# A change to a kernel

A Trainium2 kernel in raw Bass. Each change is traced through the code before it is run; then its result is given, and at the end why.

## The inputs

From the reference program:

~~~python
kernel_name = 'mk_cond_resid_d4_seqx_r8_8d15ba'
~~~

The reference program's inputs, by name, type and shape:

~~~text
x: float32 [128, 32, 128]
cond_1024: float32 [128, 128]
L0_cond_W_f: float32 [128, 128]
L0_cond_b_f: float32 [128]
L0_cond_W_i: float32 [128, 128]
L0_cond_b_i: float32 [128]
L0_cond_W_h: float32 [128, 128]
L0_cond_b_h: float32 [128]
L1_cond_W_router: float32 [8, 256]
L1_cond_router_bias: float32 [8]
L1_cond_s_w1: float32 [2, 256, 128]
L1_cond_s_w3: float32 [2, 256, 128]
L1_cond_s_w2: float32 [2, 128, 256]
L1_cond_r_w1: float32 [8, 128, 128]
L1_cond_r_w2: float32 [8, 128, 128]
L2_cond_weight: float32 [128, 128]
L3_cond_base_layer: float32 [128, 128]
L3_cond_w1: float32 [128, 128]
L3_cond_b1: float32 [128]
L3_cond_w2: float32 [128, 2048]
L3_cond_b2: float32 [2048]
L3_cond_ln_g: float32 [128]
L3_cond_ln_b: float32 [128]
~~~

## The kernel

This version passes the check below. Parts that the changes do not touch are left out, as marked.

~~~python
from contextlib import ExitStack
import concourse.bass as bass
from concourse import mybir
F32 = mybir.dt.float32
F32R = mybir.dt.float32r
ALU = mybir.AluOpType
ACT = mybir.ActivationFunctionType
AX_X = mybir.AxisListType.X
P = 128
B, S = 128, 32
N = B * S
NE, NS = 8, 4
RANK = 8
EPS = 1e-8
LN_EPS = 1e-5
GATE_EPS = 1e-9
BIG = 1e30
BANK = 512
TILES = ((0, 512), (512, 1024), (1536, 1024), (2560, 1024), (3584, 512))
NT = len(TILES)
T = 1024
TB = T // S
PAD = S + 1
NK = NS + NE
LAG = 3
NTT = N // P
GP = B // 16
V_BF, V_BI, V_BH, V_LNG, V_LNB, V_B1, V_B2 = 0, 1, 2, 3, 4, 5, 6
V_COLS = V_B2 + 2 * RANK
UP, SIDE, XUP, XDOWN, DOWN = 0, NS, 2 * NS, 2 * NS + NE, 2 * NS + 2 * NE
SPLIT_BLOCKS = 2 * NS + NE
SPLIT = (6, 7, 8, 9, 10)
W1C = (3 * NS + 2 * NE) * P
GATES_AT, MOD_AT, RANK_AT, LAST_AT = 2, 5, 7, 9
H_AT, XA_AT, XB_AT, XBT_AT = 3, 5, 6, 8
USES = ["f0", "i0", "c0", "f1", "i1", "ae", "logits0"]
for _t in range(NT):
    for _k in range(NK):
        if _k == GATES_AT:
            USES.append(f"gates{_t}")
        USES.append(f"z{_t}.{_k}")
        if _k < NS:
            USES.append(f"g{_t}.{_k}")
        if _k == 0 and _t + 1 < NT:
            USES.append(f"c{_t + 1}")
        if _t == 0:
            USES += {H_AT: ["h"], XA_AT: ["xa"], XB_AT: ["xb"], XBT_AT: ["xbT"]}.get(_k, [])
        else:
            USES += {MOD_AT: [f"mod{_t - 1}"], RANK_AT: [f"rank{_t - 1}"], LAST_AT: [f"last{_t - 1}"]}.get(_k, [])
    if _t + 1 < NT:
        USES.append(f"logits{_t + 1}")
    if _t + 2 < NT:
        USES += [f"f{_t + 2}", f"i{_t + 2}"]
USES += [f"mod{NT - 1}", f"rank{NT - 1}", f"last{NT - 1}"]
PAIRS = 3
PLACE = {name: (i % PAIRS, i // PAIRS) for i, name in enumerate(USES)}
def build(nc, xT, w0, w1, w2, w3, cond, condT, wr, vec, rbias, outT, gates_dram):
    with ExitStack() as ctx:
        def sb(name, shape, dt=F32):
            return ctx.enter_context(nc.sbuf_tensor(name, shape, dt))
        def sem(name):
            return ctx.enter_context(nc.semaphore(name))
        X = sb("X", [P, N])
        xs_hi = [sb(f"xs_hi{i}", [P, T], F32R) for i in range(2)]
        xs_lo = [sb(f"xs_lo{i}", [P, T], F32R) for i in range(2)]
        w1_hi = sb("w1_hi", [P, SPLIT_BLOCKS * P], F32R)
        w1_lo = sb("w1_lo", [P, SPLIT_BLOCKS * P], F32R)
        wd_sb = sb("wd_sb", [P, NK * P])
# ... lines 69 to 72 left out
        x0_lo = sb("x0_lo", [P, T], F32R)
        w0_hi = sb("w0_hi", [P, 3 * P], F32R)
        w0_lo = sb("w0_lo", [P, 3 * P], F32R)
        wd_hi = sb("wd_hi", [P, len(SPLIT) * P], F32R)
# ... lines 77 to 85 left out
        post = sb("post", [P, 3 * T])
        w0_sb = sb("w0_sb", [P, 3 * P])
        w2_sb = sb("w2_sb", [P, 2 * P])
        w3_sb = sb("w3_sb", [P, P + 2 * P * RANK])
        XA = sb("XA", [P, T])
        XBT = sb("XBT", [P, T])
# ... lines 92 to 101 left out
        BT = P // S
# ... lines 103 to 120 left out
        XB = um
        gate_rows = [g_rows[:, e, :] for e in range(6)] + [w3_sb[:, P + i * T:P + (i + 1) * T] for i in range(2)]
        assert B * RANK == T and SPLIT_BLOCKS * P <= 2 * T
        class Layer0:
            def __init__(self, t):
                n = TILES[t][1]
                self.nb, self.n, self.pn = n // S, n, n // S * PAD
                if t == 0:
                    rows = g_rows[:, :, :].rearrange("p a b -> p (a b)")
                    self.F, self.C = rows[:, 0:n], rows[:, n:2 * n]
                    self.G, self.Sum, self.fp, self.seeds = (rows[:, i * T:i * T + self.pn] for i in range(1, 5))
                else:
                    self.F, self.C = Fb[:, 0:n], Cb[:, 0:n]
                    self.G, self.Sum, self.fp, self.seeds = (b[:, 0:self.pn] for b in (Gb, Sb, fp, seeds))
                self.ones, self.mask = ones_R[:, 0:self.pn], mask_H[:, 0:n]
            def steps(self, padded):
                return padded.rearrange("p (b s) -> p b s", s=PAD)[:, :, 1:PAD]
        layer0 = [Layer0(t) for t in range(NT)]
        class Route:
            def __init__(self, t):
                nt = TILES[t][1] // P
                self.nt, self.w = nt, nt * NE
                self.S, self.SEL, self.OH1, self.OH2, self.TMP = (
                    route[:, i, 0:nt * NE].rearrange("p (t e) -> p t e", e=NE) for i in range(5))
                self.flat_S = route[:, 0, 0:nt * NE]
                self.by_e = route[:, 5, 0:nt * NE]
                self.out = self.by_e.rearrange("p (e t) -> p t e", e=NE)
                self.red = red[:, :, 0:nt]
        routes = [Route(t) for t in range(NT)]
        pair = [ctx.enter_context(nc.psum_tensor(f"pair{i}", [P, T], F32)) for i in range(PAIRS)]
        acc = ctx.enter_context(nc.psum_tensor("acc", [P, T], F32))
# ... lines 152 to 177 left out
        w0_rounded, w0_split, wd_rounded, wd_split = (
            sem("w0_rounded"), sem("w0_split"), sem("wd_rounded"), sem("wd_split"))
# ... lines 180 to 184 left out
        END = NT - 1
        END_N = TILES[END][1]
        END_PIECES = [(h, slice(h * END_N // 2, (h + 1) * END_N // 2)) for h in range(2)]
        def at(h):
            return slice(h * BANK, h * BANK + END_N // 2)
        def tile(buf, t):
            c0, n = TILES[t]
            return buf[:, c0:c0 + n]
        def by_batch(ap):
            return ap.rearrange("p (b s) -> p b s", s=S)
        def per_batch(tab, c0, n):
            return tab[:, c0 // S:(c0 + n) // S].unsqueeze(2).to_broadcast([P, n // S, S])
        def w1_of(i):
            return w1_hi[:, i * P:(i + 1) * P], w1_lo[:, i * P:(i + 1) * P]
        def w1_third(i):
            return slice(i * NE * P, (i + 1) * NE * P)
        def wait_filled(eng, name):
            s, n = PLACE[name]
            eng.wait_ge(filled[s], n + 1)
            return pair[s], drained[s]
        def wait_drained(eng, name):
            s, n = PLACE[name]
            eng.wait_ge(drained[s], n + 1)
        def take_pair(pe, name):
            s, n = PLACE[name]
            if n > 0:
                pe.wait_ge(drained[s], n)
            return pair[s], filled[s]
        def split_count(t, k):
            return (t - 1) * len(SPLIT) + SPLIT.index(k) + 1
        def split_before(t, k):
            c = split_count(t, k) - LAG - 1
            return (c // len(SPLIT) + 1, SPLIT[c % len(SPLIT)]) if c >= 0 else None
        block = ctx.enter_context(nc.Block())
        @block.sync
        def _(sp):
            sp.dma_start(w0_sb[:, :], w0).then_inc(w0_in, 16)
            sp.dma_start(condT_sb[:, :], condT).then_inc(small_in, 16)
            sp.dma_start(wr_sb[:, :], wr).then_inc(small_in, 16)
# ... lines 224 to 232 left out
            for t in range(NT):
                c0, n = TILES[t]
                at = gates_dram[NE * c0:NE * (c0 + n)]
                wait_drained(sp, f"gates{t}")
                sp.dma_start(at.rearrange("(r c) -> r c", c=P), gates_T[0:routes[t].w, :]).then_inc(gates_out, 16)
                sp.wait_ge(gates_out, 16 * (t + 1))
# ... lines 239 to 248 left out
            for h, c in END_PIECES:
                sp.wait_ge(end_y, h + 1)
                sp.dma_start(tile(outT, END)[:, c], y[:, c]).then_inc(y_out, 16)
            sp.wait_ge(y_out, 16 * (NT + 1))
        @block.gpsimd
        def _(pool):
# ... lines 255 to 268 left out
            def seed(t):
                l, b0 = layer0[t], TILES[t][0] // S
                nc.gpsimd.tensor_copy(l.seeds.rearrange("p (b s) -> p b s", s=PAD)[:, :, 0:1],
                                      condT_sb[:, b0:b0 + l.nb].unsqueeze(2)).then_inc(seeded, 1)
# ... lines 273 to 292 left out
            nc.gpsimd.affine_select(out=own[:, :, :], in_=own[:, :, :], compare_op=ALU.is_ge, fill=0.0,
                                    base=RANK - 1, pattern=[[RANK, 16], [0, S]],
                                    channel_multiplier=-1).then_inc(own_ready, 1)
            for t in range(2, NT):
                pool.wait_ge(init_scan, t)
                seed(t)
        @block.scalar
        def _(a):
            a.dma_start(tile(X, 0), tile(xT, 0)).then_inc(x_in[0], 16)
            a.dma_start(vec_sb[:, :], vec).then_inc(vec_in, 16)
            a.preload_act_table_set("sigmoid_and_others")
            a.wait_ge(vec_in, 16)
            a.wait_ge(const_step, 2)
            def gates(t):
                l = layer0[t]
                if t >= 2:
                    a.wait_ge(x1_ready, t)
                ps, read = wait_filled(a, f"f{t}")
                nc.scalar.activation(l.F, ps[:, 0:l.n], ACT.Sigmoid, bias=vec_sb[:, V_BF:V_BF + 1]).then_inc(read, 1)
                ps, read = wait_filled(a, f"i{t}")
                nc.scalar.activation(l.G[:, 0:l.n], ps[:, 0:l.n], ACT.Sigmoid,
                                     bias=vec_sb[:, V_BI:V_BI + 1]).then_inc(read, 1)
            def reciprocal(t):
                l = layer0[t]
                a.wait_ge(gate_sum, t + 1)
                nc.scalar.activation(l.Sum[:, 0:l.n], l.Sum[:, 0:l.n], ACT.Ln).then_inc(log_sum, 1)
                a.wait_ge(log_sum, t + 1)
                nc.scalar.activation(l.Sum[:, 0:l.n], l.Sum[:, 0:l.n], ACT.Exp, scale=-1.0).then_inc(recip_sum, 1)
            def add_eps(t):
                l = layer0[t]
                a.wait_ge(f_normed, t + 1)
                nc.scalar.activation(l.steps(l.fp), l.steps(l.fp), ACT.Identity,
                                     bias=eps_c[:, 0:1]).then_inc(f_padded, 1)
            def scores(t):
                ps, read = wait_filled(a, f"logits{t}")
                nc.scalar.activation(routes[t].flat_S, ps[:, 0:routes[t].w], ACT.Sigmoid).then_inc(read, 1)
            def store_gates(t):
                ps, read = wait_filled(a, f"gates{t}")
                if t > 0:
                    a.wait_ge(gates_out, 16 * t)
                nc.scalar.copy(gates_T[0:routes[t].w, :], ps[0:routes[t].w, 0:P]).then_inc(read, 1)
            def activate(t, k):
                n = TILES[t][1]
                ps, read = wait_filled(a, f"z{t}.{k}")
                old = (t, k - 4) if k >= 4 else (t - 1, k + NK - 4)
                if old[0] >= 1 and old[1] in SPLIT:
                    a.wait_ge(hid_lo, split_count(*old))
                elif old[0] >= 0:
                    a.wait_ge(chunk_done, old[0] * NK + old[1] + 1)
                nc.scalar.activation(act[:, k % 4, 0:n], ps[:, 0:n], ACT.Silu if k < NS else ACT.Gelu).then_inc(read, 1)
            def round_hidden(t, k):
                n = TILES[t][1]
                a.wait_ge(gated, t * NE + k - NS + 1)
                before = split_before(t, k)
                if before is not None:
                    a.wait_ge(chunk_done, before[0] * NK + before[1] + 1)
                i = (split_count(t, k) - 1) % LAG
                nc.scalar.copy(h_hi[:, i, 0:n], act[:, k % 4, 0:n]).then_inc(hid_hi, 1)
            def round_first_input(t):
                a.wait_ge(x_in[t], 16)
                if t > 2:
                    wait_filled(a, f"c{t - 1}")
                nc.scalar.copy(x0_hi[:, 0:TILES[t][1]], tile(X, t)).then_inc(x0_rounded, 1)
            def round_input(t):
                a.wait_ge(x1_ready, t + 1)
                if t >= 3:
                    wait_filled(a, f"z{t - 2}.{NK - 1}")
                nc.scalar.copy(xs_hi[t % 2][:, 0:TILES[t][1]], tile(X, t)).then_inc(x1_hi, 1)
            def round_w1(i):
                a.wait_ge(w1_in[i], 16)
                nc.scalar.copy(w1_hi[:, w1_third(i)], w1_raw[:, w1_third(i)]).then_inc(w1_rounded, 1)
            def generated(name, dst, col):
                ps, read = wait_filled(a, name)
                for r in range(RANK):
                    done = nc.scalar.activation(dst.rearrange("p (b r) -> p r b", r=RANK)[:, r, :],
                                                ps[:, r * B:(r + 1) * B], ACT.Identity,
                                                bias=vec_sb[:, col + r:col + r + 1])
                done.then_inc(read, 1)
            def output(t):
                n = TILES[t][1]
                ps, read = wait_filled(a, f"last{t}")
                nc.scalar.copy(y[:, 0:n], ps[:, 0:n]).then_inc(read, 1)
            gates(0)
            a.preload_act_table_set("natural_log_exp_and_others")
            reciprocal(0)
            a.wait_ge(ln_var, 1)
            nc.scalar.activation(rs[:, 0:1], mv[:, 1:2], ACT.Ln, bias=eps_c[:, 1:2]).then_inc(ln_log, 1)
            a.wait_ge(d_full, 1)
            nc.scalar.activation(dT[:, :], d_ps, ACT.Ln, bias=eps_c[:, 0:1]).then_inc(d_log, 1)
            add_eps(0)
            a.wait_ge(ln_log, 1)
            nc.scalar.activation(rs[:, 1:2], rs[:, 0:1], ACT.Exp, scale=-0.5).then_inc(ln_rs, 1)
            a.wait_ge(d_log, 1)
            nc.scalar.activation(dT[:, :], dT[:, :], ACT.Exp, scale=-0.5).then_inc(d_ready, 1)
            a.preload_act_table_set("sigmoid_and_others")
            gates(1)
            for t in range(NT):
                if t > 0:
                    a.preload_act_table_set("sigmoid_and_others")
                scores(t)
                if t > 0 and t + 1 < NT:
                    gates(t + 1)
                if t + 1 < NT:
                    a.preload_act_table_set("natural_log_exp_and_others")
                    reciprocal(t + 1)
                a.preload_act_table_set("silu_and_others")
                for k in range(NS):
                    activate(t, k)
                    if k == (2 if t == 0 else 1) and t + 1 < NT:
                        add_eps(t + 1)
                    if k == 2:
                        store_gates(t)
                a.preload_act_table_set("gelu_and_others")
                for k in range(NS, NK):
                    if t == 0 and k == 4:
                        ps, read = wait_filled(a, "h")
                        nc.scalar.activation(hT[:, :], ps[:, 0:B], ACT.Gelu,
                                             bias=vec_sb[:, V_B1:V_B1 + 1]).then_inc(read, 1)
                    activate(t, k)
                    if t > 0 and k - 1 in SPLIT:
                        round_hidden(t, k - 1)
                    if k == 6 and t + 2 < NT:
                        round_first_input(t + 2)
                    if t == 0:
                        if k == XA_AT:
                            generated("xa", XA[:, :], V_B2)
                        if k == XB_AT:
                            generated("xb", XB, V_B2 + RANK)
                        if k == XBT_AT:
                            ps, read = wait_filled(a, "xbT")
                            nc.scalar.copy(XBT[:, :], ps[:, :]).then_inc(read, 1)
                        if k in (7, 8):
                            round_w1(k - 7)
                        if k == 9:
                            nc.scalar.copy(w0_hi[:, :], w0_sb[:, :]).then_inc(w0_rounded, 1)
                        if k == 10:
                            a.wait_ge(wd_in, 16)
                            c = slice((SPLIT[0] - NS) * P, (SPLIT[-1] + 1 - NS) * P)
                            nc.scalar.copy(wd_hi[:, :], wd_sb[:, c]).then_inc(wd_rounded, 1)
                    if k == 8 and t + 1 < NT:
                        round_input(t + 1)
                    if k == LAST_AT + 1 and t > 0:
                        output(t - 1)
            ps = pair[PLACE[f"last{END}"][0]]
            for h, c in END_PIECES:
                a.wait_ge(end_last, h + 1)
                nc.scalar.copy(y[:, c], ps[:, at(h)]).then_inc(end_y, 1)
        @block.vector
        def _(v):
            v.wait_ge(ident_ready, 1)
            nc.vector.tensor_reduce(fourth[:, :], ident[:, :].rearrange("p (t q) -> p q t", q=BT), AX_X,
                                    ALU.add).then_inc(fourth_ready, 1)
            v.wait_ge(fourth_ready, 1)
            nc.vector.tensor_copy(quarter[:, :, :],
                                  fourth[:, :].unsqueeze(2).to_broadcast([P, BT, S])).then_inc(cl_spread, 1)
            def modulation():
                v.wait_ge(small_in, 16 * 2)
                v.wait_ge(w2_in, 16)
                nc.vector.tensor_scalar(ysT[:, :], condT_sb[:, :], float(P) ** -0.5, None, ALU.mult).then_inc(mod_in, 1)
                nc.vector.tensor_tensor(wsq[:, :], w2_sb[:, 0:P], w2_sb[:, 0:P], ALU.mult).then_inc(mod_in, 1)
                nc.vector.tensor_tensor(w2_sb[:, P:2 * P], w2_sb[:, P:2 * P], ident[:, :], ALU.add).then_inc(w2_ready, 1)
                v.wait_ge(mod_in, 1)
                nc.vector.tensor_tensor(ysq[:, :], ysT[:, :], ysT[:, :], ALU.mult).then_inc(mod_in, 1)
                v.wait_ge(cond_in, 16)
                nc.vector.bn_stats(st6[:, :], cond_sb[:, :]).then_inc(ln_stats, 1)
                v.wait_ge(ln_stats, 1)
                nc.vector.bn_aggr(mv[:, :], st6[:, :]).then_inc(ln_var, 1)
            def sum_gates(t):
                l = layer0[t]
                wait_drained(v, f"f{t}")
                wait_drained(v, f"i{t}")
                nc.vector.scalar_tensor_tensor(out=l.Sum[:, 0:l.n], in0=l.F, scalar=EPS, in1=l.G[:, 0:l.n],
                                               op0=ALU.add, op1=ALU.add).then_inc(gate_sum, 1)
            def candidate(t):
                l = layer0[t]
                ps, read = wait_filled(v, f"c{t}")
                wait_drained(v, f"i{t}")
                nc.vector.scalar_tensor_tensor(out=l.C, in0=ps[:, 0:l.n], scalar=vec_sb[:, V_BH:V_BH + 1],
                                               in1=l.G[:, 0:l.n], op0=ALU.add, op1=ALU.mult).then_inc(read, 1)
            def normalise(t):
                l = layer0[t]
                v.wait_ge(recip_sum, t + 1)
                nc.vector.tensor_tensor(l.steps(l.fp), by_batch(l.F), by_batch(l.Sum[:, 0:l.n]),
                                        ALU.mult).then_inc(f_normed, 1)
                wait_drained(v, f"c{t}")
                nc.vector.tensor_tensor(l.C, l.C, l.Sum[:, 0:l.n], ALU.mult).then_inc(info, 1)
            def scan_initial(t):
                l = layer0[t]
                v.wait_ge(f_padded, t + 1)
                v.wait_ge(seeded, t + 1)
                v.wait_ge(info, t + 1)
                nc.vector.tensor_tensor_scan(l.Sum, l.fp, l.seeds, 0.0, ALU.mult, ALU.add).then_inc(init_scan, 1)
            def scan_scaling(t):
                l = layer0[t]
                nc.vector.tensor_tensor_scan(l.G[:, ::-1], l.fp[:, ::-1], l.ones[:, ::-1], 1.0, ALU.mult,
                                             ALU.add).then_inc(scaling, 1)
            def add_initial(t):
                l = layer0[t]
                v.wait_ge(init_scan, t + 1)
                nc.vector.tensor_tensor(by_batch(tile(X, t)), by_batch(tile(X, t)), l.steps(l.Sum),
                                        ALU.add).then_inc(x_initial, 1)
            def weigh(t):
                l = layer0[t]
                v.wait_ge(scaling, t + 1)
                nc.vector.tensor_tensor(by_batch(l.C), by_batch(l.C), l.steps(l.G), ALU.mult).then_inc(weighed, 1)
            def accumulate(t):
                l = layer0[t]
                v.wait_ge(weighed, t + 1)
                nc.vector.tensor_tensor_scan(l.F, l.mask, l.C, 0.0, ALU.mult, ALU.add).then_inc(hidden, 1)
            def first_residual(t):
                l = layer0[t]
                v.wait_ge(hidden, t + 1)
                v.wait_ge(x_initial, t + 1)
                nc.vector.tensor_tensor(tile(X, t), tile(X, t), l.F, ALU.add).then_inc(x1_ready, 1)
            def split_input(t):
                n = TILES[t][1]
                v.wait_ge(x1_hi, t)
                nc.vector.tensor_tensor(xs_lo[t % 2][:, 0:n], tile(X, t), xs_hi[t % 2][:, 0:n].bitcast(F32),
                                        ALU.subtract).then_inc(x1_lo, 1)
            def split_w1(i):
                v.wait_ge(w1_rounded, i + 1)
                c = w1_third(i)
                nc.vector.tensor_tensor(w1_lo[:, c], w1_raw[:, c], w1_hi[:, c].bitcast(F32),
                                        ALU.subtract).then_inc(w1_split, 1)
            steps = [0]
            def link(ins):
                beside(ins)
                v.wait_ge(route_step, steps[0])
            def beside(ins):
                steps[0] += 1
                ins.then_inc(route_step, 1)
            def over_e(r, m):
                return m.unsqueeze(2).to_broadcast([P, r.nt, NE])
            def each_t(r, m):
                return m.unsqueeze(1).to_broadcast([P, r.nt, NE])
            def best(r, one_hot, m, f):
                link(nc.vector.tensor_reduce(m, r.SEL, AX_X, ALU.max))
                link(nc.vector.tensor_tensor(one_hot, r.SEL, over_e(r, m), ALU.is_equal))
                link(nc.vector.tensor_tensor(one_hot, one_hot, each_t(r, rank_e[:, :]), ALU.mult))
                link(nc.vector.tensor_reduce(f, one_hot, AX_X, ALU.max))
                link(nc.vector.tensor_tensor(one_hot, one_hot, over_e(r, f), ALU.is_equal))
            def route_first(t):
                r = routes[t]
                wait_drained(v, f"logits{t}")
                link(nc.vector.tensor_tensor(r.SEL, r.S, each_t(r, rb_sb[:, :]), ALU.add))
                best(r, r.OH1, r.red[:, 0, :], r.red[:, 1, :])
            def route_second(t):
                r = routes[t]
                link(nc.vector.scalar_tensor_tensor(out=r.SEL, in0=r.OH1, scalar=-BIG, in1=r.SEL,
                                                    op0=ALU.mult, op1=ALU.add))
                best(r, r.OH2, r.red[:, 2, :], r.red[:, 3, :])
            def route_gates(t):
                r = routes[t]
                total, share, half = r.red[:, 4, :], r.red[:, 5, :], r.red[:, 0, :]
                link(nc.vector.tensor_tensor(r.OH1, r.OH1, r.OH2, ALU.add))
                link(nc.vector.tensor_tensor(r.TMP, r.S, r.OH1, ALU.mult))
                link(nc.vector.tensor_reduce(total, r.TMP, AX_X, ALU.add))
                beside(nc.vector.tensor_scalar(half, total, GATE_EPS, 0.5, ALU.is_le, ALU.mult))
                link(nc.vector.tensor_scalar(share, total, GATE_EPS, None, ALU.add))
                link(nc.vector.reciprocal(share, share))
                link(nc.vector.scalar_tensor_tensor(out=share, in0=total, scalar=GATE_EPS, in1=share,
                                                    op0=ALU.is_gt, op1=ALU.mult))
                beside(nc.vector.tensor_tensor(r.TMP, r.TMP, over_e(r, share), ALU.mult))
                link(nc.vector.tensor_tensor(r.OH1, r.OH1, over_e(r, half), ALU.mult))
                if t > 0:
                    wait_filled(v, f"gates{t - 1}")
                nc.vector.tensor_tensor(r.out, r.TMP, r.OH1, ALU.add).then_inc(gates_made, 1)
            def multiply(t, k):
                n = TILES[t][1]
                wait_drained(v, f"z{t}.{k}")
                h = act[:, k % 4, 0:n]
                if k >= NS:
                    e = k - NS
                    v.wait_ge(gates_in[e], 16 * (t + 1))
                    nc.vector.tensor_tensor(h, h, gate_rows[e][:, 0:n], ALU.mult).then_inc(gated, 1)
                    return
                ps, read = wait_filled(v, f"g{t}.{k}")
                nc.vector.scalar_tensor_tensor(out=h, in0=ps[:, 0:n], scalar=0.5, in1=h, op0=ALU.mult,
                                               op1=ALU.mult).then_inc(read, 1)
            def split_hidden(t, k):
                n = TILES[t][1]
                c = split_count(t, k)
                i = (c - 1) % LAG
                v.wait_ge(hid_hi, c)
                nc.vector.tensor_tensor(h_lo[:, i, 0:n], act[:, k % 4, 0:n], h_hi[:, i, 0:n].bitcast(F32),
                                        ALU.subtract).then_inc(hid_lo, 1)
            def split_first_input(t):
                n = TILES[t][1]
                v.wait_ge(x0_rounded, t - 1)
                nc.vector.tensor_tensor(x0_lo[:, 0:n], tile(X, t), x0_hi[:, 0:n].bitcast(F32),
                                        ALU.subtract).then_inc(x0_split, 1)
            def second_residual(t):
                c0, n = TILES[t]
                v.wait_ge(chunk_done, (t + 1) * NK)
                if t > 0:
                    wait_filled(v, f"last{t - 1}")
                nc.vector.scalar_tensor_tensor(out=x2[:, 0:n], in0=acc[:, 0:n], scalar=0.25, in1=tile(X, t),
                                               op0=ALU.mult, op1=ALU.add).then_inc(x2_ready, 1)
                v.wait_ge(x2_ready, t + 1)
                nc.vector.tensor_tensor(by_batch(xm[:, 0:n]), by_batch(x2[:, 0:n]), per_batch(ysT, c0, n),
                                        ALU.mult).then_inc(xm_ready, 1)
            def third_residual(t):
                c0, n = TILES[t]
                if t == 0:
                    v.wait_ge(d_ready, 1)
                ps, read = wait_filled(v, f"mod{t}")
                nc.vector.tensor_tensor(by_batch(x3[:, 0:n]), by_batch(ps[:, 0:n]), per_batch(dT, c0, n),
                                        ALU.mult).then_inc(read, 1)
                wait_drained(v, f"mod{t}")
                nc.vector.tensor_tensor(x3[:, 0:n], x3[:, 0:n], x2[:, 0:n], ALU.add).then_inc(x3_ready, 1)
            def mask_rank(t):
                n = TILES[t][1]
                if t == 0:
                    v.wait_ge(own_ready, 3)
                else:
                    v.wait_ge(y_out, 16 * t)
                ps, read = wait_filled(v, f"rank{t}")
                nc.vector.tensor_tensor(um[:, 0:n].rearrange("p (g n) -> p g n", n=BANK),
                                        ps[:, 0:n].rearrange("p (g n) -> p g n", n=BANK),
                                        own[:, :, :].rearrange("p b s -> p (b s)").unsqueeze(1)
                                        .to_broadcast([P, n // BANK, BANK]), ALU.mult).then_inc(read, 1)
            sum_gates(0)
            modulation()
            candidate(0)
            v.wait_ge(tile_mask, 3)
            v.wait_ge(cl_full, 1)
# ... lines 619 to 622 left out
            normalise(0)
            scan_initial(0)
            v.wait_ge(scan_consts, 16)
            scan_scaling(0)
            add_initial(0)
            weigh(0)
            v.wait_ge(ln_rs, 1)
            nc.vector.tensor_scalar(xn[:, :], cond_sb[:, :], mv[:, 0:1], rs[:, 1:2], ALU.subtract,
                                    ALU.mult).then_inc(ln_out, 1)
            accumulate(0)
            first_residual(0)
            ps, read = wait_filled(v, "ae")
            nc.vector.tensor_scalar(aeT[:, :], ps[:, 0:B], vec_sb[:, V_LNG:V_LNG + 1], vec_sb[:, V_LNB:V_LNB + 1],
                                    ALU.mult, ALU.add).then_inc(read, 1)
            sum_gates(1)
            v.wait_ge(rbias_in, 16)
            for t in range(NT):
                more = t + 1 < NT
                route_first(t)
                route_second(t)
                if t > 0 and more:
                    sum_gates(t + 1)
                route_gates(t)
                if t > 0 and more:
                    candidate(t + 1)
                    normalise(t + 1)
                for k in range(NK):
                    multiply(t, k)
                    if t > 0 and k - 1 in SPLIT:
                        split_hidden(t, k - 1)
                    if t == 1 and k == 5:
                        v.wait_ge(wd_rounded, 1)
                        c = slice((SPLIT[0] - NS) * P, (SPLIT[-1] + 1 - NS) * P)
                        nc.vector.tensor_tensor(wd_lo[:, :], wd_sb[:, c], wd_hi[:, :].bitcast(F32),
                                                ALU.subtract).then_inc(wd_split, 1)
                    if t == 0 and k == 10:
                        v.wait_ge(w0_rounded, 1)
                        nc.vector.tensor_tensor(w0_lo[:, :], w0_sb[:, :], w0_hi[:, :].bitcast(F32),
                                                ALU.subtract).then_inc(w0_split, 1)
                    if k == 8 and t + 2 < NT:
                        split_first_input(t + 2)
                    if t > 0:
                        if k == 0:
                            second_residual(t - 1)
                        if k == MOD_AT + 1:
                            third_residual(t - 1)
                        if k == RANK_AT + 1:
                            mask_rank(t - 1)
                    if t == 0:
                        if k == 0:
                            candidate(1)
                        if k == 1:
                            normalise(1)
                        if k == 3:
                            scan_initial(1)
                        if k == 4:
                            scan_scaling(1)
                        if k == 5:
                            add_initial(1)
                            weigh(1)
                        if k == 6:
                            accumulate(1)
                        if k == 7:
                            first_residual(1)
                        if k == 9:
                            split_input(1)
                        if k in (9, 10):
                            split_w1(k - 9)
                    elif more:
                        if k == 1:
                            scan_initial(t + 1)
                        if k == 2:
                            scan_scaling(t + 1)
                        if k == 3:
                            add_initial(t + 1)
                        if k == 4:
                            weigh(t + 1)
                        if k == 5:
                            accumulate(t + 1)
                        if k == 7:
                            first_residual(t + 1)
                        if k == 9:
                            split_input(t + 1)
            c0, n = TILES[END]
            for h, c in END_PIECES:
                p0, pn = c0 + c.start, c.stop - c.start
                v.wait_ge(chunk_done, NT * NK)
                wait_filled(v, f"last{END - 1}")
                nc.vector.scalar_tensor_tensor(out=x2[:, c], in0=acc[:, c], scalar=0.25, in1=tile(X, END)[:, c],
                                               op0=ALU.mult, op1=ALU.add).then_inc(end_x2, 1)
                v.wait_ge(end_x2, h + 1)
                nc.vector.tensor_tensor(by_batch(xm[:, c]), by_batch(x2[:, c]), per_batch(ysT, p0, pn),
                                        ALU.mult).then_inc(end_xm, 1)
            ps = pair[PLACE[f"mod{END}"][0]]
            for h, c in END_PIECES:
                p0, pn = c0 + c.start, c.stop - c.start
                v.wait_ge(end_mod, h + 1)
                nc.vector.tensor_tensor(by_batch(x3[:, c]), by_batch(ps[:, at(h)]), per_batch(dT, p0, pn),
                                        ALU.mult).then_inc(end_mul, 1)
# ... lines 722 to 730 left out
        def _(pe):
            def pieces(n):
                return [slice(i, i + BANK) for i in range(0, n, BANK)]
            def split_product(ps, w_hi, w_lo, x_hi, x_lo, n, first=True, last=True, before_lo=None):
                for w, x in ((w_hi, x_hi), (w_lo, x_hi), (w_hi, x_lo)):
                    if x is x_lo and before_lo is not None:
                        before_lo()
                    for c in pieces(n):
                        mm = nc.tensor.matmul(ps[:, c], w, x[:, c], start=first and w is w_hi and x is x_hi,
                                              stop=last and x is x_lo)
                return mm
            def whole_product(ps, w, x, n, first=True, last=True):
                for c in pieces(n):
                    mm = nc.tensor.matmul(ps[:, c], w, x[:, c], start=first, stop=last)
                return mm
            def project(t, m):
                ps, full = take_pair(pe, f"{'fic'[m]}{t}")
                pe.wait_ge(x_in[t], 16)
                c = slice(m * P, (m + 1) * P)
                if t < 2:
                    whole_product(ps, w0_sb[:, c], tile(X, t), TILES[t][1]).then_inc(full, 1)
                else:
                    pe.wait_ge(w0_split, 1)
                    pe.wait_ge(x0_split, t - 1)
                    split_product(ps, w0_hi[:, c], w0_lo[:, c], x0_hi, x0_lo, TILES[t][1]).then_inc(full, 1)
            def logits(t):
                r = routes[t]
                t0 = TILES[t][0] // P
                ps, full = take_pair(pe, f"logits{t}")
                nc.tensor.matmul(ps[:, 0:r.w], quarter[:, :, :].rearrange("p q s -> p (q s)"),
                                 cl_sb[:, t0:t0 + r.nt, :].rearrange("p t e -> p (t e)"), start=True, stop=False)
                pe.wait_ge(x1_ready, t + 1)
                for i in range(r.nt):
                    mm = nc.tensor.matmul(ps[:, i * NE:(i + 1) * NE], X[:, (t0 + i) * P:(t0 + i + 1) * P],
                                          wr_sb[:, 0:NE], start=False, stop=(i == r.nt - 1))
                mm.then_inc(full, 1)
            def raw_of(i):
                return w1_raw[:, i * P:(i + 1) * P]
            def fill(t, k):
                n = TILES[t][1]
                up, side = (UP + k if k < NS else XUP + k - NS), SIDE + k
                ps, full = take_pair(pe, f"z{t}.{k}")
                if t == 0:
                    if k == 0:
                        pe.wait_ge(w1_in[0], 16)
                    if k == NS:
                        pe.wait_ge(w1_in[1], 16)
                    whole_product(ps, raw_of(up), tile(X, 0), n).then_inc(full, 1)
                else:
                    if k == 0:
                        pe.wait_ge(x1_hi, t)
                        pe.wait_ge(w1_split, 1)
                    if t == 1 and k == NS:
                        pe.wait_ge(w1_split, 2)
                    split_product(ps, *w1_of(up), xs_hi[t % 2], xs_lo[t % 2], n,
                                  before_lo=(lambda: pe.wait_ge(x1_lo, t)) if k == 0 else None).then_inc(full, 1)
                if k >= NS:
                    return
                ps, full = take_pair(pe, f"g{t}.{k}")
                if t == 0:
                    whole_product(ps, raw_of(side), tile(X, 0), n).then_inc(full, 1)
                else:
                    split_product(ps, *w1_of(side), xs_hi[t % 2], xs_lo[t % 2], n).then_inc(full, 1)
            def collect(t, k, half=None):
                n = TILES[t][1]
                first, last = k == 0, k == NK - 1
                if k < NS:
                    wait_drained(pe, f"g{t}.{k}")
                else:
                    pe.wait_ge(gated, t * NE + k - NS + 1)
                i = NE + k if k < NS else k - NS
                if t == 0 or k not in SPLIT:
                    mm = whole_product(acc, wd_sb[:, i * P:(i + 1) * P], act[:, k % 4, :], n, first, last)
                else:
                    count, w = split_count(t, k), slice(SPLIT.index(k) * P, (SPLIT.index(k) + 1) * P)
                    i = (count - 1) % LAG
                    pe.wait_ge(hid_hi, count)
                    if count == 1:
                        pe.wait_ge(wd_split, 1)
                    mm = split_product(acc, wd_hi[:, w], wd_lo[:, w], h_hi[:, i, :], h_lo[:, i, :], n, first, last,
                                       before_lo=lambda: pe.wait_ge(hid_lo, count))
                mm.then_inc(chunk_done, 1)
            def transpose_gates(t):
                r = routes[t]
                ps, full = take_pair(pe, f"gates{t}")
                pe.wait_ge(gates_made, t + 1)
                nc.tensor.transpose(ps[0:r.w, 0:P], r.by_e, ident[:, :]).then_inc(full, 1)
            def modulated(t):
                n = TILES[t][1]
                ps, full = take_pair(pe, f"mod{t}")
                pe.wait_ge(xm_ready, t + 1)
                whole_product(ps, w2_sb[:, 0:P], xm, n).then_inc(full, 1)
            def grouped(ps, w, x, c0, n, first=True, last=True):
                for c in pieces(n):
                    g = (c0 + c.start) // BANK
                    mm = nc.tensor.matmul(ps[:, c], w[:, g * P:(g + 1) * P], x[:, c], start=first, stop=last)
                return mm
            def rank_products(t):
                c0, n = TILES[t]
                ps, full = take_pair(pe, f"rank{t}")
                if t == 0:
                    wait_drained(pe, "xa")
                pe.wait_ge(x3_ready, t + 1)
                grouped(ps, XA, x3, c0, n).then_inc(full, 1)
            def last_products(t):
                c0, n = TILES[t]
                ps, full = take_pair(pe, f"last{t}")
                if t == 0:
                    pe.wait_ge(w2_ready, 1)
                    wait_drained(pe, "xbT")
                whole_product(ps, w2_sb[:, P:2 * P], x3, n, last=False)
                wait_drained(pe, f"rank{t}")
                grouped(ps, XBT, um, c0, n, first=False).then_inc(full, 1)
            def generate(i, name):
                ps, full = take_pair(pe, name)
                for r in range(RANK):
                    c = P + (i * RANK + r) * P
                    mm = nc.tensor.matmul(ps[:, r * B:(r + 1) * B], w3_sb[:, c:c + P], hT[:, :], start=True, stop=True)
                mm.then_inc(full, 1)
            pe.wait_ge(w0_in, 16)
            for m in range(3):
                project(0, m)
            pe.wait_ge(mod_in, 3)
            nc.tensor.matmul(d_ps, wsq[:, :], ysq[:, :], start=True, stop=True).then_inc(d_full, 1)
            pe.wait_ge(small_in, 16 * 2)
            nc.tensor.matmul(cl_ps, condT_sb[:, :], wr_sb[:, NE:2 * NE], start=True, stop=True).then_inc(cl_full, 1)
            for m in range(2):
                project(1, m)
            pe.wait_ge(ln_out, 1)
            pe.wait_ge(ident_ready, 1)
            ps, full = take_pair(pe, "ae")
            nc.tensor.transpose(ps[:, 0:P], xn[:, :], ident[:, :]).then_inc(full, 1)
            pe.wait_ge(cl_spread, 2)
            logits(0)
            pe.wait_ge(d_ready, 1)
            for t in range(NT):
                for k in range(NK):
                    if k == GATES_AT:
                        transpose_gates(t)
                    fill(t, k)
                    if k == 0:
                        if t + 1 < NT:
                            project(t + 1, 2)
                        if t > 0:
                            for i in range(NK - LAG, NK):
                                collect(t - 1, i)
                    if k >= LAG:
                        if k == LAG and t > 0:
                            pe.wait_ge(x2_ready, t)
                        if t == 0 and k == LAG:
                            pe.wait_ge(wd_in, 16)
                        collect(t, k - LAG)
                    if t == 0:
                        if k == H_AT:
                            wait_drained(pe, "ae")
                            pe.wait_ge(w3_in, 16)
                            ps, full = take_pair(pe, "h")
                            nc.tensor.matmul(ps[:, 0:B], w3_sb[:, 0:P], aeT[:, :], start=True,
                                             stop=True).then_inc(full, 1)
# ... lines 890 to 892 left out
                        if k == XB_AT:
                            generate(1, "xb")
                        if k == XBT_AT:
                            wait_drained(pe, "xb")
                            ps, full = take_pair(pe, "xbT")
                            for g in range(GP):
                                mm = nc.tensor.transpose(ps[:, g * P:(g + 1) * P], XB[:, g * P:(g + 1) * P], ident[:, :])
                            mm.then_inc(full, 1)
                    else:
                        if k == MOD_AT:
                            modulated(t - 1)
                        if k == RANK_AT:
                            rank_products(t - 1)
                        if k == LAST_AT:
                            last_products(t - 1)
                if t + 1 < NT:
                    logits(t + 1)
                if t + 2 < NT:
                    project(t + 2, 0)
                    project(t + 2, 1)
            c0, n = TILES[END]
            for k in range(NK - LAG, NK):
                collect(END, k)
            g = slice(c0 // BANK * P, (c0 // BANK + 1) * P)
            ps, _ = take_pair(pe, f"mod{END}")
            for h, c in END_PIECES:
                pe.wait_ge(end_xm, h + 1)
                nc.tensor.matmul(ps[:, at(h)], w2_sb[:, 0:P], xm[:, c], start=True, stop=True).then_inc(end_mod, 1)
            ps, _ = take_pair(pe, f"rank{END}")
            for h, c in END_PIECES:
                pe.wait_ge(end_x3, h + 1)
                nc.tensor.matmul(ps[:, at(h)], XA[:, g], x3[:, c], start=True, stop=True).then_inc(end_rank, 1)
            ps, _ = take_pair(pe, f"last{END}")
            for h, c in END_PIECES:
                nc.tensor.matmul(ps[:, at(h)], w2_sb[:, P:2 * P], x3[:, c], start=True, stop=False)
                pe.wait_ge(end_um, h + 1)
                nc.tensor.matmul(ps[:, at(h)], XBT[:, g], um[:, c], start=False, stop=True).then_inc(end_last, 1)
def kernel(x, cond_1024, L0_cond_W_f, L0_cond_b_f, L0_cond_W_i, L0_cond_b_i, L0_cond_W_h, L0_cond_b_h,
# ... lines 931 to 936 left out
    def a(v):
        return np.asarray(v)
    def blocks(w):
        return [w[i].T for i in range(w.shape[0])]
# ... lines 941 to 960 left out
    args = [nc.dram_tensor(name, v.shape, mybir.dt.from_np(v.dtype), kind="ExternalInput").ap()
            for name, v in arrays.items()]
    out = nc.dram_tensor("outT", (P, N), F32, kind="ExternalOutput").ap()
    gates_dram = nc.dram_tensor("gates_dram", (NE * N,), F32, kind="Internal").ap()
# ... lines 965 to 968 left out
~~~

## The check

Each version is built for the chip and then run in the instruction-level simulator with its race detector on. The run must end, and the outputs must be finite and agree with the reference within bounds. A version can fail by a data race, a semaphore race, a deadlock, NaN or inf, wrong values, a read of memory that it has not written, or a refusal by the build. The simulator fills memory that was never written with NaN and refuses most reads of bytes that still belong to an earlier tile.

## Change 1, to the kernel above

~~~diff
--- before.py
+++ after.py
@@ -31,7 +31,8 @@
 SPLIT_BLOCKS = 2 * NS + NE
 SPLIT = (6, 7, 8, 9, 10)
 W1C = (3 * NS + 2 * NE) * P
-GATES_AT, MOD_AT, RANK_AT, LAST_AT = 2, 5, 7, 9
+GATES_AT, MOD_AT, RANK_AT, LAST_AT = 1, 4, 6, 8
+SIGMOID_AT = 9
 H_AT, XA_AT, XB_AT, XBT_AT = 3, 5, 6, 8
 USES = ["f0", "i0", "c0", "f1", "i1", "ae", "logits0"]
 for _t in range(NT):
@@ -41,16 +42,18 @@
         USES.append(f"z{_t}.{_k}")
         if _k < NS:
             USES.append(f"g{_t}.{_k}")
-        if _k == 0 and _t + 1 < NT:
-            USES.append(f"c{_t + 1}")
+        if _t == 0 and _k == 0:
+            USES.append("c1")
         if _t == 0:
             USES += {H_AT: ["h"], XA_AT: ["xa"], XB_AT: ["xb"], XBT_AT: ["xbT"]}.get(_k, [])
         else:
             USES += {MOD_AT: [f"mod{_t - 1}"], RANK_AT: [f"rank{_t - 1}"], LAST_AT: [f"last{_t - 1}"]}.get(_k, [])
-    if _t + 1 < NT:
-        USES.append(f"logits{_t + 1}")
-    if _t + 2 < NT:
-        USES += [f"f{_t + 2}", f"i{_t + 2}"]
+        if _k == SIGMOID_AT and _t + 1 < NT:
+            USES.append(f"logits{_t + 1}")
+        if _k == SIGMOID_AT and _t + 2 < NT:
+            USES += [f"f{_t + 2}", f"i{_t + 2}"]
+        if _k == SIGMOID_AT + 1 and _t + 2 < NT:
+            USES.append(f"c{_t + 2}")
 USES += [f"mod{NT - 1}", f"rank{NT - 1}", f"last{NT - 1}"]
 PAIRS = 3
 PLACE = {name: (i % PAIRS, i // PAIRS) for i, name in enumerate(USES)}
@@ -386,12 +389,9 @@
             nc.scalar.activation(dT[:, :], dT[:, :], ACT.Exp, scale=-0.5).then_inc(d_ready, 1)
             a.preload_act_table_set("sigmoid_and_others")
             gates(1)
+            scores(0)
+            nc.scalar.copy(w0_hi[:, :], w0_sb[:, :]).then_inc(w0_rounded, 1)
             for t in range(NT):
-                if t > 0:
-                    a.preload_act_table_set("sigmoid_and_others")
-                scores(t)
-                if t > 0 and t + 1 < NT:
-                    gates(t + 1)
                 if t + 1 < NT:
                     a.preload_act_table_set("natural_log_exp_and_others")
                     reciprocal(t + 1)
@@ -423,16 +423,20 @@
                             nc.scalar.copy(XBT[:, :], ps[:, :]).then_inc(read, 1)
                         if k in (7, 8):
                             round_w1(k - 7)
-                        if k == 9:
-                            nc.scalar.copy(w0_hi[:, :], w0_sb[:, :]).then_inc(w0_rounded, 1)
                         if k == 10:
                             a.wait_ge(wd_in, 16)
                             c = slice((SPLIT[0] - NS) * P, (SPLIT[-1] + 1 - NS) * P)
                             nc.scalar.copy(wd_hi[:, :], wd_sb[:, c]).then_inc(wd_rounded, 1)
                     if k == 8 and t + 1 < NT:
                         round_input(t + 1)
-                    if k == LAST_AT + 1 and t > 0:
+                    if k == LAST_AT and t > 0:
                         output(t - 1)
+                    if k == SIGMOID_AT and t + 1 < NT:
+                        a.preload_act_table_set("sigmoid_and_others")
+                        scores(t + 1)
+                        if t + 2 < NT:
+                            gates(t + 2)
+                        a.preload_act_table_set("gelu_and_others")
             ps = pair[PLACE[f"last{END}"][0]]
             for h, c in END_PIECES:
                 a.wait_ge(end_last, h + 1)
@@ -588,6 +592,8 @@
                     wait_filled(v, f"last{t - 1}")
                 nc.vector.scalar_tensor_tensor(out=x2[:, 0:n], in0=acc[:, 0:n], scalar=0.25, in1=tile(X, t),
                                                op0=ALU.mult, op1=ALU.add).then_inc(x2_ready, 1)
+            def modulate(t):
+                c0, n = TILES[t]
                 v.wait_ge(x2_ready, t + 1)
                 nc.vector.tensor_tensor(by_batch(xm[:, 0:n]), by_batch(x2[:, 0:n]), per_batch(ysT, c0, n),
                                         ALU.mult).then_inc(xm_ready, 1)
@@ -636,15 +642,12 @@
                                     ALU.mult, ALU.add).then_inc(read, 1)
             sum_gates(1)
             v.wait_ge(rbias_in, 16)
+            route_first(0)
+            route_second(0)
+            route_gates(0)
             for t in range(NT):
                 more = t + 1 < NT
-                route_first(t)
-                route_second(t)
                 if t > 0 and more:
-                    sum_gates(t + 1)
-                route_gates(t)
-                if t > 0 and more:
-                    candidate(t + 1)
                     normalise(t + 1)
                 for k in range(NK):
                     multiply(t, k)
@@ -655,15 +658,15 @@
                         c = slice((SPLIT[0] - NS) * P, (SPLIT[-1] + 1 - NS) * P)
                         nc.vector.tensor_tensor(wd_lo[:, :], wd_sb[:, c], wd_hi[:, :].bitcast(F32),
                                                 ALU.subtract).then_inc(wd_split, 1)
-                    if t == 0 and k == 10:
+                    if t == 0 and k == 2:
                         v.wait_ge(w0_rounded, 1)
                         nc.vector.tensor_tensor(w0_lo[:, :], w0_sb[:, :], w0_hi[:, :].bitcast(F32),
                                                 ALU.subtract).then_inc(w0_split, 1)
-                    if k == 8 and t + 2 < NT:
-                        split_first_input(t + 2)
                     if t > 0:
                         if k == 0:
                             second_residual(t - 1)
+                        if k == 1:
+                            modulate(t - 1)
                         if k == MOD_AT + 1:
                             third_residual(t - 1)
                         if k == RANK_AT + 1:
@@ -673,36 +676,34 @@
                             candidate(1)
                         if k == 1:
                             normalise(1)
-                        if k == 3:
-                            scan_initial(1)
-                        if k == 4:
-                            scan_scaling(1)
-                        if k == 5:
-                            add_initial(1)
-                            weigh(1)
+                    if more:
+                        if k == (3 if t == 0 else 1):
+                            scan_initial(t + 1)
+                        if k == (4 if t == 0 else 2):
+                            scan_scaling(t + 1)
+                        if k == (5 if t == 0 else 3):
+                            add_initial(t + 1)
+                        if k == (5 if t == 0 else 4):
+                            weigh(t + 1)
                         if k == 6:
-                            accumulate(1)
-                        if k == 7:
-                            first_residual(1)
-                        if k == 9:
-                            split_input(1)
-                        if k in (9, 10):
-                            split_w1(k - 9)
-                    elif more:
-                        if k == 1:
-                            scan_initial(t + 1)
-                        if k == 2:
-                            scan_scaling(t + 1)
-                        if k == 3:
-                            add_initial(t + 1)
-                        if k == 4:
-                            weigh(t + 1)
-                        if k == 5:
                             accumulate(t + 1)
                         if k == 7:
                             first_residual(t + 1)
+                        if k == 8 and t + 2 < NT:
+                            split_first_input(t + 2)
                         if k == 9:
                             split_input(t + 1)
+                        if k == SIGMOID_AT + 1:
+                            route_first(t + 1)
+                            if t + 2 < NT:
+                                sum_gates(t + 2)
+                            route_second(t + 1)
+                        if k == SIGMOID_AT + 2:
+                            if t + 2 < NT:
+                                candidate(t + 2)
+                            route_gates(t + 1)
+                    if t == 0 and k in (9, 10):
+                        split_w1(k - 9)
             c0, n = TILES[END]
             for h, c in END_PIECES:
                 p0, pn = c0 + c.start, c.stop - c.start
@@ -869,9 +870,9 @@
                         transpose_gates(t)
                     fill(t, k)
                     if k == 0:
-                        if t + 1 < NT:
-                            project(t + 1, 2)
-                        if t > 0:
+                        if t == 0:
+                            project(1, 2)
+                        else:
                             for i in range(NK - LAG, NK):
                                 collect(t - 1, i)
                     if k >= LAG:
@@ -905,11 +906,14 @@
                             rank_products(t - 1)
                         if k == LAST_AT:
                             last_products(t - 1)
-                if t + 1 < NT:
-                    logits(t + 1)
-                if t + 2 < NT:
-                    project(t + 2, 0)
-                    project(t + 2, 1)
+                    if k == SIGMOID_AT:
+                        if t + 1 < NT:
+                            logits(t + 1)
+                        if t + 2 < NT:
+                            project(t + 2, 0)
+                            project(t + 2, 1)
+                    if k == SIGMOID_AT + 1 and t + 2 < NT:
+                        project(t + 2, 2)
             c0, n = TILES[END]
             for k in range(NK - LAG, NK):
                 collect(END, k)
~~~

### Trace

1. The diff, in order.
   - Constants: `GATES_AT, MOD_AT, RANK_AT, LAST_AT` go from 2, 5, 7, 9 to 1, 4, 6, 8, and `SIGMOID_AT = 9` is new.
   - `USES`: c1 stays after k=0 of tile 0. logits, f and i move to k=9 and later c's to k=10. This renumbers every PSUM pair slot through `PLACE`.
   - ACT prologue: `scores(0)` and the copy into `w0_hi` precede the loop, and the per-tile scores/gates head goes.
   - ACT loop: `output` moves to k=8. Scores and gates for later tiles come at k=9, with table preloads.
   - DVE: `modulate` is split out of `second_residual`. Routing of tile 0 precedes the loop and later routing sits at k=10 and 11. `w0_lo` is made at k=2. The scans are regrouped.
   - PE: project of c, logits, f and i move to match `USES`.

2. Slot numbering for the first uses. The list starts f0=0, i0=1, c0=2, f1=3, i1=4, ae=5, logits0=6. Tile 0 then appends z0.0=7, g0.0=8, c1=9. At k=1 `if _k == GATES_AT` puts gates0=10 ahead of z0.1=11 and g0.1=12. At k=2 come z0.2=13 and g0.2=14. With `PAIRS = 3`, slot 1 holds i0, i1, z0.0, gates0, z0.2 with n = 0, 1, 2, 3, 4.

3. Does PE issue in that same order? In the loop, `if k == GATES_AT: transpose_gates(t)` precedes `fill(t, k)`. `project(1, 2)` follows `fill(0, 0)`. So k=0 gives z0.0, g0.0, c1; k=1 gives gates0, z0.1, g0.1; k=2 gives z0.2, g0.2. At k=9 come z0.9, then logits1, f2, i2; at k=10 z0.10, then c2. For t=1, mod0 follows z1.4, rank0 follows z1.6 and last0 follows z1.8. The order agrees with `USES`, so each counter still names one use.

4. Does the prologue reach the loop? `scores(0)` waits for logits0, which needs x1_ready 1, cl_spread 2 and, for slot 0, f1 drained; `gates(1)` drains f1 just before. The DVE supplies x1_ready in `first_residual(0)` before its routing. `route_first(0)` waits for logits0 drained, given by `scores(0)`. `route_gates(0)` skips the t > 0 wait and gives gates_made 1. The new `w0_hi` copy reads `w0_sb` after ACT has seen f0 filled, and PE made f0 after `pe.wait_ge(w0_in, 16)`. This stretch completes as far as the printed lines show.

5. Who drains gates0, and when? The only increment is in `store_gates`: `nc.scalar.copy(gates_T[0:routes[t].w, :], ps[0:routes[t].w, 0:P]).then_inc(read, 1)`. The ACT loop over `range(NS)` still calls `activate(t, k)` first and then `if k == 2: store_gates(t)`. The diff moved the fill from k=2 to k=1 and left this call at k=2. Question: can z0.2 be filled before gates0 is drained?

6. Run PE by hand.
   - z0.0 waits drained[1] >= 2, met by i0 and i1.
   - g0.0 takes slot 2 after ae is read.
   - c1 takes slot 0 after logits0 is drained.
   - gates0 waits drained[1] >= 3, met when `activate(0, 0)` finishes, and gates_made 1.
   - z0.1 takes slot 2 and waits drained[2] >= 3, met by c0, ae and g0.0; the last comes from `multiply(0, 0)`.
   - g0.1 takes slot 0 and waits drained[0] >= 4, met once `candidate(1)` has read c1.
   - z0.2 is slot 1, n = 4, so `pe.wait_ge(drained[s], n)` asks drained[1] >= 4.
   Increments so far are i0, i1 and z0.0, one each: 3. The fourth can only be that of gates0.

7. Run ACT by hand. After `reciprocal(1)` come `activate(0, 0)` and `activate(0, 1)`; z0.1 is filled, so both go through. Then `activate(0, 2)` calls `wait_filled(a, "z0.2")`, which asks filled[1] >= 5. PE has raised filled[1] for i0, i1, z0.0 and gates0: 4. The fifth increment belongs to z0.2's last matmul, behind the PE wait of step 6. `store_gates(0)` lies behind this ACT wait in ACT's program.
   The circle closes: PE waits for ACT's gates copy, and ACT waits for PE's z0.2 before reaching that copy.

8. Can another engine break it? DVE passes `multiply(0, 1)` and `normalise(1)` (recip_sum 2 comes from `reciprocal(1)`). Then `multiply(0, 2)` waits for z0.2 drained, which is also behind ACT. SP sits at `wait_drained(sp, "gates0")` and increments no pair counter. Pool's printed lines touch none of the drained counters; the left-out lines there cannot move the ACT call. The Trainium skill's PSUM page says GpSimd has no PSUM access, so Pool could not evacuate the pair either. TensorE pulling weight loads ahead does not help: the skill's TensorE page keeps matmuls in program order.

9. Did the earlier constants avoid this? With gates0 placed at k=2, the next uses were z0.2, g0.2, then z0.3 on the same slot. `activate(0, 2)` needed only z0.2, so `store_gates` ran before z0.3 was required. Moving the use one k earlier makes z0.2 itself the third successor. The distance is three for every t, because two uses (z and g of k=1) lie between.

10. Remaining places, briefly. `modulate(t-1)` at k=1 raises xm_ready before `modulated` at PE k=4. `output(t-1)` at ACT k=8 drains last and `mask_rank` waits on y_out, as before. The k=10 routing pieces have their waits: `route_first(t+1)` waits logits drained, and `sum_gates(t+2)` waits f and i drained. `w0_lo` at k=2 comes after `w0_rounded`. All of these lie at or past the point where the queues stop, except the `w0_hi` copy, which step 4 covers.

11. Weighing. The cycle of steps 6 and 7 depends on fixed program order and exact counts, not on timing: drained[1] stays 3 against 4, and filled[1] stays 4 against 5. No printed access before it is unordered, and no operand is of a new kind that the build would reject. The forecast is a deadlock in tile 0 at k=2, between PE's `take_pair` for z0.2 and ACT's `activate(0, 2)` ahead of `store_gates(0)`.

Verdict before the run: it deadlocks (chance of passing: 2 in 100).

### Result

The version deadlocked.

~~~text
DeadlockException: Deadlock detected!
simulate(): machine quiescent with 30 timeline(s) still parked — deadlock:
  core 0 I-1347: parked on SemWait { wait: SyncWait { sync_type: semaphore, id: 125, ant_name: Some("pair_drained1"), wait_mode: sem_ge_imm, wait_value: Some(4), wait_reg: None }, receive_overhead_ns: 29 }
  core 0 I-209: parked on SemWait { wait: SyncWait { sync_type: semaphore, id: 146, ant_name: Some("init_scan"), wait_mode: sem_ge_imm, wait_value: Some(2), wait_reg: None }, receive_overhead_ns: 35 }
  core 0 I-259: parked on SemWait { wait: SyncWait { sync_type: semaphore, id: 122, ant_name: Some("pair_filled1"), wait_mode: sem_ge_imm, wait_value: Some(5), wait_reg: None }, receive_overhead_ns: 8 }
[cut]
~~~

## Trying a fix

Steps 5 to 7 found it. I-1347 wants `pair_drained1` at 4: PE at z0.2, needing the gates0 drain. I-259 wants `pair_filled1` at 5: ACT in `activate(0, 2)`, ahead of `store_gates(0)`. `init_scan` 2 follows downstream; the rest is cut.

~~~diff
--- before.py
+++ after.py
@@ -401,5 +401,5 @@
                     if k == (2 if t == 0 else 1) and t + 1 < NT:
                         add_eps(t + 1)
-                    if k == 2:
+                    if k == GATES_AT:
                         store_gates(t)
                 a.preload_act_table_set("gelu_and_others")
~~~

ACT now copies the gates after `activate(t, 1)`, so `pair_drained1` reaches 4 before z0.2 is required. The copy's own needs, gates_made and the earlier gates_out, are met before it. Recounting the later uses three places back, including last, logits, f, i and c around k=8 to 11, shows no second circle. The remaining risk is an alias or SP wait in left-out lines that the first stop hid. Chance of passing: 83 in 100.

The patched version passed the check.

The run confirms that the build and the check accept the copy at `GATES_AT`; the patched version was not run on a chip. It cures the fault and adds no wait: the fill stays at k=1, and only the copy's place on ACT's queue moves. The message names no engine for I-1347: SP's `wait_drained(sp, "gates0")` also asks for 4, so "PE at z0.2" is a likely reading. Under either reading the missing fourth increment is that of the gates0 copy.

## Why change 1 failed

The rule comes from `take_pair` and `PAIRS = 3`: a use must be drained before the third use after it is filled, so its drain must not stand behind a wait for that third use. In the first kernel `GATES_AT` was 2, which made the third use z0.3, and the copy came before ScalarE's wait for it.

A chip would hang too: the waits are unsatisfiable in program order, which the Trainium skill's page on hangs names as a cause. Not run.

The trace in hindsight. Steps 6 and 7 decided it, and they hold; so do the slot numbers of step 2 on which they rest.

Step 1 has one false remark: the change does not renumber every slot. The uses from f0 to c1 and from z0.2 to z0.9 keep their numbers, and between them only gates0, z0.1 and g0.1 move. The forecast does not rest on that remark.

Step 8 places SP at `wait_drained(sp, "gates0")` although SP lines before it are left out, and leans on left-out Pool lines; the cycle needs neither. The first result settles that no other engine breaks the circle, and that the prologue of step 4 completes. The patched version passed, which settles for the check that the moves of step 10 are sound; for the chip it settles nothing. The trace named no second fault, and the patched version's run showed none.

To carry over. When a constant moves the fill of a rotating PSUM pair, look for the consumer still placed by a literal index, and check on its queue that it drains the pair before any wait for the use that takes the same pair next, or for anything that the filling engine issues behind that use.
